# A change to a kernel

A Trainium2 kernel in Tile for eight cores. Each change is traced through the code before it is run; then its result is given, and at the end why.

## The inputs

From the reference program:

~~~python
kernel_name = 'mk_adj_ffn_d2_adj_r2_d70013'
~~~

The reference program's inputs, by name, type and shape, before any split over the cores:

~~~text
x: bfloat16 [128, 64, 128]
adj: bfloat16 [64, 64]
L0_gnn_W1: bfloat16 [128, 128]
L0_gnn_b1: bfloat16 [128]
L0_gnn_W2: bfloat16 [128, 128]
L0_gnn_b2: bfloat16 [128]
L0_ffn_Wg: bfloat16 [128, 8]
L0_ffn_bg: bfloat16 [8]
L0_ffn_W1: bfloat16 [8, 128, 512]
L0_ffn_b1: bfloat16 [8, 512]
L0_ffn_W2: bfloat16 [8, 512, 128]
L0_ffn_b2: bfloat16 [8, 128]
L1_gnn_Wg0: bfloat16 [128, 128]
L1_gnn_bg0: bfloat16 [128]
L1_gnn_Wg1: bfloat16 [128, 128]
L1_gnn_bg1: bfloat16 [128]
L1_gnn_Wih: bfloat16 [4, 512, 128]
L1_gnn_Whh: bfloat16 [4, 512, 128]
L1_gnn_bih: bfloat16 [4, 512]
L1_gnn_bhh: bfloat16 [4, 512]
L1_ffn_W1: bfloat16 [128, 512]
L1_ffn_b1: bfloat16 [512]
L1_ffn_Wg: bfloat16 [512, 8]
L1_ffn_bg: bfloat16 [8]
L1_ffn_Wd: bfloat16 [8, 512, 128]
L1_ffn_bd: bfloat16 [8, 128]
~~~

## The kernel

This version passes the check below. Parts that the changes do not touch are left out, as marked.

~~~python
import concourse.bass as bass
from concourse import mybir
F32 = mybir.dt.float32
BF = mybir.dt.bfloat16
F16 = mybir.dt.float16
I32 = mybir.dt.int32
A = mybir.AluOpType
AF = mybir.ActivationFunctionType
X = mybir.AxisListType.X
SC = 15.0
KP = 0.4
N = 64
F1 = 32
class Eig:
    def __init__(self, tc, adj, sb, ps, ps2, bg=None):
        self.tc, self.nc, self.adj, self.sb, self.ps, self.ps2 = tc, tc.nc, adj, sb, ps, ps2
        self.bg = bg
        self.cs = ps2
    def work(self, n=1):
        r = None
        for _ in range(n):
            if self.bg is not None:
                r = next(self.bg, None)
                if r is None:
                    self.bg = None
        return r
    def t(self, shape, dt=F32, name=None):
        pool = self.sb if name[:3] in ("st_", "ct_") or name == "e_TMP" else self.cs
        return pool.tile(shape, dt, name=name)
    def p(self, shape, tag, pool=None, dt=F32):
        tg, bufs = {"cps": ("A", 2), "ccp": ("B", 1), "sps": ("S", 1), "cnt1": ("N", 1), "warm": ("W", 1), "cnt": ("C", 2), "tr": ("C", 2)}[tag]
        t = self.ps.tile([128, 512], F32, name=tag, tag=tg, bufs=bufs)
        return t[0 : shape[0], 0 : shape[1]]
    def consts(self):
        nc = self.nc
        self.zb = self.t([128, 320], BF, name="c_zb")
        nc.vector.memset(self.zb[:], 0.0)
        self.mh = self.t([128, 1], name="c_mh")
        nc.vector.memset(self.mh[:], -0.5)
        ones = self.t([128, 128], name="c_ones")
        nc.vector.memset(ones[:], 1.0)
        idf = self.t([128, 128], name="c_idf")
        nc.gpsimd.affine_select(out=idf[:], in_=ones[:], pattern=[[-1, 128]], compare_op=A.is_equal, fill=0.0, base=0, channel_multiplier=1)
        idb = self.t([128, 128], BF, name="c_idb")
        nc.vector.tensor_copy(idb[:], idf[:])
        self.ones, self.idf, self.idb = ones, idf, idb
        rowi = self.t([128, 64], name="c_rowi")
        nc.gpsimd.iota(rowi[:], pattern=[[1, 64]], base=0, channel_multiplier=0, allow_small_or_imprecise_dtypes=True)
        pid = self.t([128, 1], name="c_pid")
        nc.gpsimd.iota(pid[:], pattern=[[0, 1]], base=0, channel_multiplier=1, allow_small_or_imprecise_dtypes=True)
        self.rowi, self.pidx = rowi, pid
        half = self.t([128, 64], name="c_half")
        nc.gpsimd.memset(half[:], 0.5)
        self.half = half
        self.mh64 = self.t([128, 64], name="c_mh64")
        nc.gpsimd.memset(self.mh64[:], -0.5)
        kp = self.t([128, 64], name="c_kp")
        kpi = self.t([128, 64], name="c_kpi")
        nc.vector.memset(kp[:], -1.0 / KP)
        nc.vector.memset(kp[:, 0:1], 1.0)
        nc.vector.memset(kpi[:], -KP)
        nc.vector.memset(kpi[:, 0:1], 1.0)
        z = self.t([128, 64], name="c_z")
        nc.vector.memset(z[:], 0.0)
        self.zero = z
        kps = self.t([128, 64], name="c_kps")
        kpis = self.t([128, 64], name="c_kpis")
        nc.vector.tensor_tensor_scan(kps[:], kp[:], z[:], 1.0, A.mult, A.add)
        nc.vector.tensor_tensor_scan(kpis[:], kpi[:], z[:], 1.0, A.mult, A.add)
        self.kps, self.kpis = kps, kpis
        sh = self.t([128, 128], BF, name="c_sh")
        nc.gpsimd.memset(sh[:], 0.0)
        nc.gpsimd.affine_select(out=sh[:], in_=sh[:], pattern=[[-1, 128]], compare_op=A.not_equal, fill=1.0, base=0, channel_multiplier=1)
        nc.gpsimd.affine_select(out=sh[:], in_=sh[:], pattern=[[-1, 128]], compare_op=A.not_equal, fill=-1.0, base=1, channel_multiplier=1)
        self.sh = sh
        fold = self.t([128, 64], BF, name="c_fold")
        nc.vector.tensor_tensor(out=fold[:], in0=idf[:, 0:64], in1=idf[:, 64:128], op=A.add)
        self.fold = fold
        rep = self.t([128, 128], BF, name="c_rep")
        nc.vector.memset(rep[:], 0.0)
        nc.vector.tensor_copy(rep[0:64, 0:64], idf[0:64, 0:64])
        nc.vector.tensor_copy(rep[0:64, 64:128], idf[0:64, 0:64])
        self.rep = rep
        jc = self.t([128, 1], name="c_jc")
        nc.vector.tensor_copy(jc[:], pid[:])
        nc.vector.tensor_scalar(jc[64:128, :], pid[64:128, :], -64.0, None, A.add)
        self.jc = jc
    def setup(self):
        nc = self.nc
        ab = self.ab
        af = self.t([64, 64], name="s_af")
        nc.vector.tensor_copy(af[:], ab[:])
        sps = self.p([128, 64], "cps")
        nc.tensor.matmul(sps[0:64, :], lhsT=ab[:], rhs=self.idb[0:64, 0:64], start=True, stop=False)
        nc.tensor.matmul(sps[0:64, :], lhsT=self.idb[0:64, 0:64], rhs=ab[:], start=False, stop=True)
        S = self.t([64, 64], name="s_S")
        rs = self.t([64, 1], name="s_rs")
        nc.vector.tensor_copy(S[:], sps[0:64, :])
        nc.vector.tensor_reduce(out=rs[:], in_=S[:], axis=X, op=A.add)
        dg = self.t([64, 1], name="s_dg")
        junk = self.t([64, 64], name="s_junk")
        nc.vector.tensor_tensor_reduce(out=junk[:], in0=af[:], in1=self.idf[0:64, 0:64], scale=1.0, scalar=0.0, op0=A.mult, op1=A.add, accum_out=dg[:])
        deg = self.t([64, 1], name="s_deg")
        nc.vector.tensor_tensor(out=deg[:], in0=rs[:], in1=dg[:], op=A.subtract)
        mask = self.t([64, 1], name="s_mask")
        nc.vector.tensor_scalar(mask[:], deg[:], 0.0, None, A.is_gt)
        degc = self.t([64, 1], name="s_degc")
        nc.vector.tensor_scalar(degc[:], deg[:], 1e-30, None, A.max)
        d = self.t([64, 1], name="s_d")
        nc.gpsimd.tensor_tensor(out=d[:], in0=degc[:], in1=self.mh[0:64, :], op=A.pow)
        nc.vector.tensor_tensor(out=d[:], in0=d[:], in1=mask[:], op=A.mult)
        self.filler(14)
        M1 = self.t([64, 64], name="s_M1")
        nc.vector.tensor_scalar(M1[:], S[:], d[:], SC / 2, A.mult, A.mult)
        mps = self.p([128, 64], "cps")
        nc.tensor.matmul(mps[0:64, :], lhsT=M1[:], rhs=self.idf[0:64, 0:64], start=True, stop=True)
        im = self.t([64, 1], name="s_im")
        nc.vector.tensor_scalar(im[:], mask[:], -SC, SC, A.mult, A.add)
        M = self.t([64, 64], name="s_M")
        nc.vector.tensor_scalar(M[:], mps[0:64, :], d[:], None, A.mult)
        nc.vector.scalar_tensor_tensor(out=M[:], in0=self.idf[0:64, 0:64], scalar=im[:], in1=M[:], op0=A.mult, op1=A.add)
        self.M = M
        self.filler(5)
        self.bound = (S, d, im)
    def grid(self):
        nc = self.nc
        S, d, im = self.bound
        ra = self.t([64, 1], name="s_ra")
        nc.vector.tensor_reduce(out=ra[:], in_=S[:], axis=X, op=A.add, apply_absolute_value=True)
        bn = self.t([64, 1], name="s_bn")
        nc.vector.scalar_tensor_tensor(out=bn[:], in0=ra[:], scalar=d[:], in1=d[:], op0=A.mult, op1=A.mult)
        nc.vector.tensor_scalar(bn[:], bn[:], 0.5 * SC * 1.0001, im[:], A.mult, A.add)
        self.bn = bn
    def grid_b(self):
        nc = self.nc
        bn = self.bn
        bps = self.p([128, 64], "cnt1")
        nc.tensor.matmul(bps[:], lhsT=bn[:].to_broadcast([64, 128]), rhs=self.idf[0:64, 0:64], start=True, stop=True)
        self.bps = bps
    def grid_c(self):
        nc = self.nc
        bps = self.bps
        bnd = self.t([128, 1], name="s_bnd")
        nc.vector.tensor_reduce(out=bnd[:], in_=bps[:], axis=X, op=A.max)
        nc.vector.tensor_scalar(bnd[:], bnd[:], KP, None, A.mult)
        self.bnd = bnd
        G = 128 * F1
        lam = self.t([128, F1], name="s_lam")
        nc.gpsimd.iota(lam[:], pattern=[[1, F1]], base=0, channel_multiplier=F1, allow_small_or_imprecise_dtypes=True)
        nc.vector.tensor_scalar(lam[:], lam[:], 2.0 / G, 1.0 / G - 1.0, A.mult, A.add)
        nc.vector.tensor_scalar(lam[:], lam[:], bnd[:], None, A.mult)
        self.lam1 = lam
        pb = self.t([128, F1], name="s_pb")
        nc.gpsimd.iota(pb[:], pattern=[[1, F1]], base=0, channel_multiplier=0, allow_small_or_imprecise_dtypes=True)
        nc.vector.tensor_scalar(pb[:], pb[:], 2.0 / (G * F1), 1.0 / (G * F1), A.mult, A.add)
        self.probe = pb
    def lanczos(self):
        nc = self.nc
        w = F1
        RC = self.t([64, 64], name="l_RC")
        AL = self.t([128, 64], name="l_AL")
        S = self.t([128, 64], name="l_S")
        IS = self.t([128, 64], name="l_IS")
        nal = self.t([128, 64], name="t_nal")
        b = self.t([128, 64], name="t_b")
        B = self.t([64, 64], name="l_B")
        nc.vector.tensor_copy(B[:], self.M[:])
        nc.vector.tensor_copy(RC[:, 0:1], self.idf[0:64, 0:1])
        R = [self.t([128, 64], name="l_R%d" % i) for i in range(2)]
        nc.vector.memset(R[0][:], 0.0)
        nc.vector.memset(R[0][:, 0:1], 1.0)
        nc.vector.memset(S[:, 0:1], KP * KP)
        nc.vector.memset(IS[:, 0:1], 1.0)
        junk = self.t([128, 64], name="l_junk")
        nac = [self.t([64, 1], name="l_nac%d" % i) for i in range(2)]
        rs = [self.t([64, 1], name="l_rs%d" % i) for i in range(2)]
        nc.gpsimd.memset(rs[1][:], 0.0)
        P = self.t([128, (N + 1) * w], name="st_Pa")
        Sg = self.t([128, (N + 1) * w], BF, name="ct_sa")
        Sp = self.t([128, N * w], BF, name="ct_pa")
        LA = [self.t([128, w], name="l_LA%d" % i) for i in range(2)]
        UU = [self.t([128, w], name="l_UU%d" % i) for i in range(2)]
        T2 = [self.t([128, w], name="l_T2%d" % i) for i in range(2)]
        v = lambda i: P[:, i * w : (i + 1) * w]
        nc.gpsimd.memset(v(0), 1.0)
        self.RC, self.AL, self.S, self.IS, self.nal, self.b = RC, AL, S, IS, nal, b
        CH = 8
        lu = None
        def grid_step(k):
            nc.scalar.activation(out=nal[:, k : k + 1], in_=AL[:, k : k + 1], func=AF.Copy, scale=-KP)
            la = LA[k % 2]
            nc.scalar.activation(out=la[:] if k else v(1), in_=self.lam1[:], func=AF.Identity, bias=nal[:, k : k + 1])
            if k > 0:
                nc.scalar.activation(out=b[:, k - 1 : k], in_=S[:, k : k + 1], func=AF.Copy, scale=IS[:, k - 1 : k])
                nc.scalar.activation(out=UU[k % 2][:], in_=v(k - 1), func=AF.Copy, scale=b[:, k - 1 : k])
                nc.gpsimd.tensor_tensor(out=T2[k % 2][:], in0=la[:], in1=v(k), op=A.mult)
                nc.gpsimd.tensor_tensor(out=v(k + 1), in0=T2[k % 2][:], in1=UU[k % 2][:], op=A.subtract)
            if k % CH == CH - 1:
                c = k - CH + 1
                a = c + 1 if c else 0
                nc.scalar.activation(out=Sg[:, a * w : (c + CH + 1) * w], in_=P[:, a * w : (c + CH + 1) * w], func=AF.Sign)
                nc.gpsimd.tensor_tensor(out=Sp[:, c * w : (c + CH) * w], in0=Sg[:, c * w : (c + CH) * w], in1=Sg[:, (c + 1) * w : (c + CH + 1) * w], op=A.mult)
        cnt = None
        def grid_count(c):
            for i in range(c, c + CH):
                nc.tensor.matmul(cnt[:], lhsT=self.idb[:], rhs=Sp[:, i * w : (i + 1) * w], start=(i == 0), stop=(i == N - 1))
        def lu_op():
            if lu is not None:
                next(lu, None)
        for k in range(N):
            if k == 34:
                lu = self.ludet()
            Rk, Rn = R[k % 2], R[(k + 1) % 2]
            if k > 0:
                sps = self.p([128, 1], "sps")
                nc.tensor.matmul(sps[:], lhsT=RC[:, k : k + 1].to_broadcast([64, 128]), rhs=RC[:, k : k + 1], start=True, stop=True)
                lu_op()
                nc.vector.reciprocal(IS[:, k : k + 1], sps[:])
                nc.scalar.activation(out=S[:, k : k + 1], in_=sps[:], func=AF.Copy, scale=KP * KP)
            cps = self.p([128, 64], "cps")
            nc.tensor.matmul(cps[:], lhsT=RC[:, k : k + 1].to_broadcast([64, 128]), rhs=B[:], start=True, stop=True)
            if k < N - 1:
                ccp = self.p([64, 1], "ccp")
                nc.tensor.matmul(ccp[:], lhsT=B[:], rhs=RC[:, k : k + 1], start=True, stop=True)
            lu_op()
            nc.vector.tensor_tensor_reduce(out=junk[:], in0=Rk[:], in1=cps[:], scale=IS[:, k : k + 1], scalar=0.0, op0=A.mult, op1=A.add, accum_out=AL[:, k : k + 1])
            if k < N - 1:
                nc.vector.scalar_tensor_tensor(out=nac[k % 2][:], in0=ccp[:], scalar=IS[0:64, k : k + 1], in1=rs[(k + 1) % 2][:], op0=A.mult, op1=A.subtract)
                nc.vector.scalar_tensor_tensor(out=RC[:, k + 1 : k + 2], in0=RC[:, k : k + 1], scalar=AL[0:64, k : k + 1], in1=ccp[:], op0=A.mult, op1=A.subtract)
                nc.vector.scalar_tensor_tensor(out=B[:], in0=Rk[0:64, :], scalar=nac[k % 2][:], in1=B[:], op0=A.mult, op1=A.subtract, reverse1=True)
                nc.vector.scalar_tensor_tensor(out=Rn[:], in0=Rk[:], scalar=AL[:, k : k + 1], in1=cps[:], op0=A.mult, op1=A.subtract)
                nc.scalar.activation(out=rs[k % 2][:], in_=RC[:, k : k + 1], func=AF.Copy, scale=IS[0:64, k : k + 1])
            if k == 0:
                self.grid()
            if k == 1:
                self.grid_b()
                self.grid_c()
            if k == 3:
                cnt = self.p([128, w], "cnt1")
                grid_step(0)
                grid_step(1)
            if k > 2:
                grid_step(k - 1)
            if k % CH == 3 and k > CH:
                grid_count(k - 3 - CH)
            busy = self.work() if k >= 4 else 0
            if k < N - 1:
                self.filler(4 if busy != 2 else 2)
        grid_step(N - 1)
        grid_count(N - CH)
        self.cnt1 = self.t([128, w], BF, name="e_cnt")
        nc.vector.tensor_scalar(self.cnt1[:], cnt[:], -0.5, 32.0, A.mult, A.add)
        self.lu = lu
    def filler(self, n):
        ps = self.p([128, 320], "warm")
        for _ in range(n):
            self.nc.tensor.matmul(ps[:], lhsT=self.zb[:, 0:128], rhs=self.zb[:], start=True, stop=True)
    def tables(self):
        nc = self.nc
        sqS = self.t([128, 64], name="t_sqS")
        nc.gpsimd.tensor_tensor(out=sqS[:], in0=self.IS[:], in1=self.mh64[:], op=A.pow)
        self.sqS = sqS
        tp = self.t([128, 64], name="t_tp")
        nc.gpsimd.tensor_tensor(out=tp[:], in0=self.kps[:], in1=self.IS[:], op=A.mult)
        self.tp = tp
    def sturm(self, lam, nal, b, w, name):
        nc = self.nc
        P = self.t([128, (N + 1) * w], name="st_P" + name)
        v = lambda i: P[:, i * w : (i + 1) * w]
        nc.vector.memset(v(0), 1.0)
        nc.vector.tensor_scalar(v(1), lam[:], nal[:, 0:1], None, A.add)
        tmp = [self.t([128, w], name="st_t%d_%s" % (i, name)) for i in range(2)]
        for i in range(1, N):
            for _ in range(2):
                next(self.lu, None)
            t = tmp[i % 2]
            nc.vector.scalar_tensor_tensor(out=t[:], in0=lam[:], scalar=nal[:, i : i + 1], in1=v(i), op0=A.add, op1=A.mult)
            nc.vector.scalar_tensor_tensor(out=v(i + 1), in0=v(i - 1), scalar=b[:, i - 1 : i], in1=t[:], op0=A.mult, op1=A.subtract, reverse1=True)
        return P
    def count(self, P, w, lhsT, name):
        nc = self.nc
        cps = self.p([128, w], "cnt")
        Sg = self.t([128, (N + 1) * w], BF, name="ct_s" + name)
        Sp = self.t([128, N * w], BF, name="ct_p" + name)
        CH = 16
        for c in range(0, N, CH):
            a = c + 1 if c else 0
            nc.scalar.activation(out=Sg[:, a * w : (c + CH + 1) * w], in_=P[:, a * w : (c + CH + 1) * w], func=AF.Sign)
            nc.vector.tensor_tensor(out=Sp[:, c * w : (c + CH) * w], in0=Sg[:, c * w : (c + CH) * w], in1=Sg[:, (c + 1) * w : (c + CH + 1) * w], op=A.mult)
            for i in range(c, c + CH):
                nc.tensor.matmul(cps[:], lhsT=lhsT, rhs=Sp[:, i * w : (i + 1) * w], start=(i == 0), stop=(i == N - 1))
        return cps
    def eigenvalues(self):
        nc = self.nc
        w = F1
        G = 128.0 * w
        cnt = self.cnt1
        E = self.t([128, 128], BF, name="e_E")
        c0 = self.t([128, 1], name="e_c0")
        nc.vector.tensor_copy(c0[:], cnt[:, 0:1])
        nc.vector.tensor_scalar(E[:, 0:64], self.rowi[:], c0[:], None, A.is_lt)
        nc.vector.tensor_scalar(E[:, 64:128], self.rowi[:], c0[:], None, A.is_lt)
        dps = self.p([128, w], "cnt")
        nc.tensor.matmul(dps[:], lhsT=self.sh[:], rhs=cnt[:], start=True, stop=True)
        D = self.t([128, w + 1], BF, name="e_D")
        nc.vector.memset(D[:, w : w + 1], 1.0)
        nc.vector.tensor_copy(D[:, 0:w], dps[:])
        rps = self.p([128, w + 1], "cnt")
        nc.tensor.matmul(rps[:], lhsT=E[:], rhs=D[:], start=True, stop=True)
        cm = self.t([128, w], name="e_cm")
# ... lines 311 to 316 left out
        F = 32
        lam = self.t([128, F], name="e_lam2")
        nc.vector.tensor_scalar(lam[:], self.probe[:], pos[:], self.bnd[:], A.add, A.mult)
        nal2 = self.t([128, 64], name="e_nal2")
        b2 = self.t([128, 64], name="e_b2")
# ... lines 322 to 324 left out
        nc.vector.tensor_copy(b2[64:128, 0:63], self.b[64:128, 62::-1])
        P2 = self.sturm(lam, nal2, b2, F, "b")
        c2 = self.count(P2, F, self.rep[:], "b")
        th = self.t([128, 1], name="e_th")
# ... lines 329 to 346 left out
        W = self.t([128, F], name="e_W")
# ... lines 348 to 351 left out
        lj = self.t([128, 1], name="e_lj")
        nc.vector.tensor_tensor_reduce(out=junk[:], in0=W[:], in1=lam[:], scale=1.0, scalar=0.0, op0=A.mult, op1=A.add, accum_out=lj[:])
        self.lj = lj
        PS = self.t([128, 64], name="e_PS")
        TMP = self.t([128, 64 * F], name="e_TMP")
# ... lines 357 to 359 left out
    def vectors(self):
        nc = self.nc
        PS = self.PS
# ... lines 363 to 386 left out
        C = self.t([64, 64], name="v_C")
# ... lines 388 to 390 left out
        V = self.t([64, 64], name="v_V")
# ... lines 392 to 399 left out
    def ludet(self):
# ... lines 401 to 403 left out
        W = self.t([32, 32], name="u_W")
        nc.gpsimd.tensor_tensor(out=W[:], in0=self.RC[0:32, 0:32], in1=rq[:], op=A.mult)
        for _ in range(14):
            yield 1
        rw = [self.t([32, 32], name="u_rw%d" % i) for i in range(2)]
        sc = [self.t([32, 4], name="u_sc%d" % i) for i in range(2)]
        DD = self.t([32, 2], name="u_DD")
        self.DD = DD
        for i in range(1, 32):
            r, s = rw[i % 2], sc[i % 2]
            nc.vector.stream_shuffle(r[:, i:32], W[:, i:32], [i] * 32)
            yield 1
            nc.vector.tensor_scalar(s[:, 0:1], r[:, i : i + 1], 0.0, 2.0, A.is_ge, A.mult)
            yield 1
            if i == 15:
                nc.vector.tensor_scalar(DD[:, 0:1], s[:, 0:1], -1.0, 1.0, A.mult, A.add)
# ... lines 420 to 422 left out
            nc.vector.scalar_tensor_tensor(out=s[:, 1:2], in0=s[:, 0:1], scalar=-1.0, in1=r[:, i : i + 1], op0=A.add, op1=A.add)
            yield 1
            nc.vector.reciprocal(s[:, 2:3], s[:, 1:2])
            yield 1
            nc.vector.scalar_tensor_tensor(out=s[:, 3:4], in0=W[:, i : i + 1], scalar=-1.0, in1=s[:, 2:3], op0=A.mult, op1=A.mult)
            yield 1
            nc.vector.scalar_tensor_tensor(out=W[:, i + 1 : 32], in0=r[:, i + 1 : 32], scalar=s[:, 3:4], in1=W[:, i + 1 : 32], op0=A.mult, op1=A.add)
            yield 1
    def signs(self):
        nc = self.nc
        V = self.V
        dps = self.p([64, 2], "cnt")
        nc.tensor.matmul(dps[:], lhsT=self.ones[0:32, 0:64], rhs=self.DD[:], start=True, stop=True)
        u = self.t([64, 4], name="g_u")
# ... lines 437 to 450 left out
    def transpose(self, src, name):
        nc = self.nc
        ps = self.p([64, 64], "tr")
        nc.tensor.matmul(ps[:], lhsT=src, rhs=self.idf[0:64, 0:64], start=True, stop=True)
        o = self.t([64, 64], name=name)
        nc.vector.tensor_copy(o[:], ps[:])
        return o
    def refine(self):
        nc = self.nc
        RT = self.transpose(self.RC[:], "r_RT")
        CT = self.transpose(self.C[:], "r_CT")
        ups = self.p([64, 64], "tr")
        nc.tensor.matmul(ups[:], lhsT=RT[:], rhs=CT[:], start=True, stop=True)
        U = self.t([64, 64], name="r_U")
# ... lines 465 to 467 left out
        UT = self.t([64, 64], name="r_UT")
# ... lines 469 to 471 left out
        MU = self.t([64, 64], name="r_MU")
        nc.vector.tensor_scalar(MU[:], mps[:], KP, None, A.mult)
        lps = self.p([64, 64], "tr")
        nc.tensor.matmul(lps[:], lhsT=self.lj[0:64, :].to_broadcast([64, 64]), rhs=self.idf[0:64, 0:64], start=True, stop=True)
# ... lines 476 to 490 left out
        E = self.t([64, 64], name="r_E")
# ... lines 492 to 501 left out
    def solve1(self):
        self.filler(8)
        self.setup()
        self.lanczos()
        self.work(1000)
    def solve2(self):
        self.tables()
        self.eigenvalues()
        for _ in self.lu:
            pass
        self.vectors()
        self.signs()
        return self.refine()
T = 8
def input_shard_spec():
    return {"x": (("core_a", "core_b", "hbm"), None, None)}
class Net:
    def __init__(self, tc, ins, out, sb, ps):
        self.tc, self.nc, self.ins, self.out, self.sb, self.ps = tc, tc.nc, ins, out, sb, ps
    def t(self, shape, dt=F32, name=None, bufs=None):
        tg = {"xh2": "xh", "xh3": "xh", "xh4": "xh", "xT": "zT", "zT2": "zT", "zT3": "zT", "xT2": "hT", "s_h1": "hT", "s_y1": "y", "z16b": "z16"}.get(name, name)
        pool = self.sb2 if name in ("H", "ev", "g_o", "xo", "z16", "z16b", "hT", "s_hv") else self.sb
        return pool.tile(shape, dt, name=name, tag=tg, bufs=bufs or 1)
    def pt(self, tag):
        return self.ps.tile([128, 512], F32, name="ps" + tag, tag=tag, bufs=2)
    def load(self):
        nc, ins = self.nc, self.ins
        self.eig = Eig(self.tc, ins["adj"], self.ep, self.ps, self.sb, None)
        self.eig.ab = self.t([64, 64], BF, name="s_ab")
        nc.sync.dma_start(out=self.eig.ab[:], in_=ins["adj"])
        X_ = self.t([128, T, 128], name="X")
        xb = self.t([128, T, 128], BF, name="xb")
# ... lines 534 to 576 left out
    def pre(self):
        nc = self.nc
        idb = self.eig.idb
        wwf = self.t([128, 2, 128], name="wwf")
        nc.gpsimd.tensor_copy(wwf[:], self.ww[:])
        yield 1
        c = self.pt("D")
        nc.tensor.matmul(c[:, 0:69], lhsT=self.cols[0:69, :], rhs=idb[0:69, 0:69], start=True, stop=True)
        col = self.t([128, 69], name="col")
        nc.scalar.copy(out=col[:], in_=c[:, 0:69])
        self.col = col
        self.lb = self.t([128, 16], name="lb")
        nc.gpsimd.tensor_tensor(out=self.lb[:], in0=col[:, 37:53], in1=col[:, 53:69], op=A.add)
        yield 1
        xh = self.t([128, T, 128], name="xh")
        for h in range(2):
            yield from self.ln(self.xb, xh, h, nc.gpsimd)
        xT = self.t([128, T * 128], name="xT")
        y = self.t([128, T, 128], name="y")
        for h in range(2):
            yield from self.tr32(xh, h, [(nc.scalar, xT)])
            p = self.pt("D")
            for t in range(4):
                tt = h * 4 + t
                nc.tensor.matmul(p[:, t * 128 : t * 128 + 128], lhsT=xT[:, tt * 128 : tt * 128 + 128], rhs=wwf[:, 0, :], start=True, stop=True)
                yield 2
            nc.scalar.copy(out=y[:, h * 4 : h * 4 + 4, :], in_=p[:].rearrange("p (t f) -> p t f", f=128))
            yield 1
        self.y, self.wwf, self.xh, self.xT = y, wwf, xh, xT
        self.gwf = self.t([128, 8], name="gwf")
        nc.gpsimd.tensor_copy(self.gwf[:], self.gw[:])
        self.wgf = self.t([128, 2, 128], name="wgf")
        nc.gpsimd.tensor_copy(self.wgf[:], self.wg[:])
        self.b2f = self.t([8, 2, 128], name="b2f")
        nc.gpsimd.tensor_copy(self.b2f[:], self.b2[:])
        ob = self.t([1, 128], BF, name="ob")
        nc.gpsimd.memset(ob[:], 1.0)
        self.ob = ob
        ab = self.eig.ab
        bd = self.t([128, 128], name="bda")
        nc.gpsimd.memset(bd[:], 0.0)
        p = self.pt("D")
        nc.tensor.matmul(p[0:64, 0:64], lhsT=ab[:], rhs=idb[0:64, 0:64], start=True, stop=True)
        nc.scalar.copy(out=bd[0:64, 0:64], in_=p[0:64, 0:64])
        nc.scalar.copy(out=bd[64:128, 64:128], in_=p[0:64, 0:64])
        self.bda = bd
        yield 1
        self.wT = []
        for nm, src in (("wihT", self.wih), ("whhT", self.whh)):
            o = self.t([128, 16, 128], BF, name=nm)
            for g in range(4):
                p = self.pt("D")
                for k in range(4):
                    nc.tensor.matmul(p[:, k * 128 : k * 128 + 128], lhsT=src[:, g * 4 + k, :], rhs=idb[:], start=True, stop=True)
                nc.scalar.copy(out=o[:, g * 4 : g * 4 + 4, :], in_=p[:].rearrange("p (t f) -> p t f", f=128))
                yield 1
            self.wT.append(o)
    def ln(self, x, xh, h, eng=None):
        nc = self.nc
        st = self.t([128, 4, 6], name="ln_st", bufs=2)
        mv = self.t([128, 4, 2], name="ln_mv", bufs=2)
        for t in range(4):
            nc.vector.bn_stats(out=st[:, t, :], in_=x[:, h * 4 + t, :])
            nc.vector.bn_aggr(out=mv[:, t, :], in_=st[:, t, :])
            yield 1
        rs = self.t([128, 4], name="ln_rs", bufs=2)
        nc.gpsimd.tensor_scalar(rs[:], mv[:, :, 1], 1e-5, None, A.add)
        nc.gpsimd.tensor_tensor(out=rs[:], in0=rs[:], in1=self.mhalf[:], op=A.pow)
        for t in range(4):
            (eng or nc.vector).tensor_scalar(xh[:, h * 4 + t, :], x[:, h * 4 + t, :], mv[:, t, 0:1], rs[:, t : t + 1], A.subtract, A.mult)
            yield 1
    def tr32(self, xh, h, outs):
        nc = self.nc
        p = self.pt("D")
        for t in range(4):
            nc.tensor.matmul(p[:, t * 128 : t * 128 + 128], lhsT=xh[:, h * 4 + t, :], rhs=self.eig.idf[:], start=True, stop=True)
            yield 2
        for eng, o in outs:
            if eng is nc.scalar:
                eng.copy(out=o[:, h * 512 : h * 512 + 512], in_=p[:])
            else:
                eng.tensor_copy(o[:, h * 512 : h * 512 + 512], p[:])
        yield 1
    def run(self, g):
        for _ in g:
            pass
    def gnn0(self, up, upT):
        nc = self.nc
        bu = self.t([128, 128], name="bu")
        but = self.t([128, 128], name="but")
        nc.gpsimd.memset(bu[:], 0.0)
        nc.gpsimd.memset(but[:], 0.0)
        nc.vector.tensor_copy(bu[0:64, 0:64], up)
        nc.scalar.copy(out=bu[64:128, 64:128], in_=up)
        nc.vector.tensor_copy(but[0:64, 0:64], upT)
        nc.scalar.copy(out=but[64:128, 64:128], in_=upT)
        hT = self.t([128, T * 128], name="xT2")
        o = self.t([128, T, 128], name="g_o")
        for h in range(2):
            p = self.pt("A")
            for t in range(4):
                nc.tensor.matmul(p[:, t * 128 : t * 128 + 128], lhsT=self.y[:, h * 4 + t, :], rhs=bu[:], start=True, stop=True)
            nc.scalar.activation(out=hT[:, h * 512 : h * 512 + 512], in_=p[:], func=AF.Relu, bias=self.col[:, 0:1])
        for h in range(2):
            p = self.pt("B")
            for t in range(4):
                tt = h * 4 + t
                nc.tensor.matmul(p[:, t * 128 : t * 128 + 128], lhsT=hT[:, tt * 128 : tt * 128 + 128], rhs=self.wwf[:, 1, :], start=True, stop=False)
                nc.tensor.matmul(p[:, t * 128 : t * 128 + 128], lhsT=self.ob[:], rhs=self.rows[:, 0, :], start=False, stop=True)
            nc.vector.tensor_copy(o[:, h * 4 : h * 4 + 4, :], p[:].rearrange("p (t f) -> p t f", f=128))
        for h in range(2):
# ... lines 688 to 692 left out
    def bias_acc(self, w, i):
        nc = self.nc
        wT = self.t([8, T * 128], name="wTt", bufs=1)
        for h in range(2):
            p = self.pt("D")
            for t in range(4):
                nc.tensor.matmul(p[0:8, t * 128 : t * 128 + 128], lhsT=w[:, h * 4 + t, :], rhs=self.eig.idf[:], start=True, stop=True)
            nc.scalar.copy(out=wT[:, h * 512 : h * 512 + 512], in_=p[0:8, :])
        for h in range(2):
# ... lines 702 to 707 left out
    def bc(self, ap):
        return ap.unsqueeze(2).to_broadcast([128, T, 8])
    def ffn0(self):
# ... lines 711 to 739 left out
        for e in range(8):
            H = self.t([128, 4, T * 128], F16, name="H", bufs=2)
# ... lines 742 to 757 left out
    def gnn1(self):
# ... lines 759 to 768 left out
        for l in range(2):
            for h in range(2):
# ... lines 771 to 777 left out
                for t in range(4):
                    nc.tensor.matmul(p[:, t * 128 : t * 128 + 128], lhsT=y[:, h * 4 + t, :], rhs=self.bda[:], start=True, stop=True)
                nc.scalar.activation(out=(hv if l else h1)[:, h * 512 : h * 512 + 512], in_=p[:], func=AF.Relu)
            src = h1
        self.hv = hv
    def lstm(self):
# ... lines 784 to 786 left out
        for p in range(1, 5):
            nw = 64 // p
            nb = 8 if p == 1 else 16
            for b0 in range(0, 16, nb):
                n = nb * nw
                c = None
                hh = None
                for t in range(p):
                    gs = []
                    for g in range(4):
                        if t == 0 and g == 1:
                            gs.append(None)
                            continue
                        ps = self.pt("ABCD"[g])
# ... lines 801 to 803 left out
                        if t > 0:
                            nc.tensor.matmul(ps[:, 0:n], lhsT=whh[:, (p - 1) * 4 + g, :], rhs=hh[:, 0:n], start=False, stop=True)
                        gt = self.t([128, 512], F16 if g != 2 else F32, name="lg%d" % g, bufs=2)
                        k = (p - 1) * 4 + g
                        nc.scalar.activation(out=gt[:, 0:n], in_=ps[:, 0:n], func=AF.Tanh if g == 2 else AF.Sigmoid, bias=self.lb[:, k : k + 1])
                        gs.append(gt)
                    cn = self.t([128, 512], name="lc", bufs=2)
                    nc.vector.tensor_tensor(out=cn[:, 0:n], in0=gs[0][:, 0:n], in1=gs[2][:, 0:n], op=A.mult)
                    if t > 0:
                        cf = self.t([128, 512], name="lcf", bufs=2)
                        nc.vector.tensor_tensor(out=cf[:, 0:n], in0=gs[1][:, 0:n], in1=c[:, 0:n], op=A.mult)
                        nc.vector.tensor_tensor(out=cn[:, 0:n], in0=cn[:, 0:n], in1=cf[:, 0:n], op=A.add)
                    c = cn
                    th = self.t([128, 512], F16, name="lth", bufs=2)
                    nc.scalar.activation(out=th[:, 0:n], in_=c[:, 0:n], func=AF.Tanh)
                    if t < p - 1:
                        hh = self.t([128, 512], F16, name="lhh", bufs=2)
                        nc.vector.tensor_tensor(out=hh[:, 0:n], in0=gs[3][:, 0:n], in1=th[:, 0:n], op=A.mult)
                    else:
                        o = hv[:, b0 : b0 + nb, p - 1 : (nw - 1) * p + p : p]
                        r = lambda a: a[:, 0:n].rearrange("q (b w) -> q b w", w=nw)
                        nc.vector.tensor_tensor(out=o, in0=r(gs[3]), in1=r(th), op=A.mult)
        for h in range(2):
            p = self.pt("A")
            for t in range(4):
                tt = h * 4 + t
                nc.tensor.matmul(p[:, t * 128 : t * 128 + 128], lhsT=self.hv[:, tt * 128 : tt * 128 + 128], rhs=self.eig.idb[:], start=True, stop=True)
            xs = self.X[:, h * 4 : h * 4 + 4, :]
            nc.vector.tensor_tensor(out=xs, in0=xs, in1=p[:].rearrange("p (t f) -> p t f", f=128), op=A.add)
    def ffn1(self):
# ... lines 834 to 838 left out
            self.run(self.tr32(xh, h, [(nc.vector, z16)]))
        H = self.t([128, 4, T * 128], F16, name="H", bufs=2)
        for c in range(4):
            for h in range(2):
                p = self.pt("A")
                nc.tensor.matmul(p[:], lhsT=self.fw1[:, c * 128 : c * 128 + 128], rhs=z16[:, h * 512 : h * 512 + 512], start=True, stop=True)
                nc.scalar.activation(out=H[:, c, h * 512 : h * 512 + 512], in_=p[:], func=AF.Gelu, bias=self.col[:, 33 + c : 34 + c])
        lp = self.pt("D")
        for t in range(T):
            for c in range(4):
                nc.tensor.matmul(lp[:, t * 8 : t * 8 + 8], lhsT=H[:, c, t * 128 : t * 128 + 128], rhs=self.fwg[:, c, :], start=(c == 0), stop=False)
            nc.tensor.matmul(lp[:, t * 8 : t * 8 + 8], lhsT=self.ob[:], rhs=self.r8[:, 1, :], start=False, stop=True)
        lg = self.t([128, T, 8], name="lgb")
        mx = self.t([128, T], name="mxb")
        lv = lp[:, 0:64].rearrange("p (t e) -> p t e", e=8)
        nc.vector.tensor_reduce(out=mx[:], in_=lv, axis=X, op=A.max)
        nc.vector.tensor_tensor(out=lg[:], in0=lv, in1=self.bc(mx[:]), op=A.subtract)
        th = self.t([128, T, 8], name="thb")
        nc.scalar.activation(out=th[:], in_=lg[:], func=AF.Tanh, scale=0.5)
        dn = self.t([128, T, 8], name="dnb")
        nc.vector.tensor_scalar(dn[:], th[:], -1.0, 1.0, A.mult, A.add)
        nc.vector.reciprocal(dn[:], dn[:])
        nc.vector.scalar_tensor_tensor(out=dn[:], in0=th[:], scalar=1.0, in1=dn[:], op0=A.add, op1=A.mult)
        sm = self.t([128, T], name="smb")
        nc.vector.tensor_reduce(out=sm[:], in_=dn[:], axis=X, op=A.add)
        nc.vector.reciprocal(sm[:], sm[:])
        w = self.t([128, T, 8], name="w_e2")
        nc.vector.tensor_scalar(w[:], lg[:], 0.0, None, A.is_ge)
        nc.vector.tensor_tensor(out=w[:], in0=w[:], in1=self.bc(sm[:]), op=A.mult)
        self.bias_acc(w, 1)
        for e in range(8):
            for h in range(2):
                p = self.pt("B")
                for t in range(4):
                    tt = h * 4 + t
                    for c in range(4):
                        nc.tensor.matmul(p[:, t * 128 : t * 128 + 128], lhsT=H[:, c, tt * 128 : tt * 128 + 128], rhs=self.wd[:, e, c, :], start=(c == 0), stop=(c == 3))
                for t in range(4):
                    tt = h * 4 + t
                    nc.vector.scalar_tensor_tensor(out=self.X[:, tt, :] if e < 7 else self.xo[:, tt, :], in0=p[:, t * 128 : t * 128 + 128], scalar=w[:, tt, e : e + 1], in1=self.X[:, tt, :], op0=A.mult, op1=A.add)
    def go(self):
        nc = self.nc
        self.ep = self.tc.tile_pool(name="ep", bufs=1)
        self.load()
        self.mhalf = self.t([128, 4], name="mhalf")
        nc.gpsimd.memset(self.mhalf[:], -0.5)
        self.eig.consts()
        self.eig.bg = self.pre()
        PS = lambda n: self.tc.tile_pool(name=n, bufs=2, space=bass.MemoryType.PSUM)
        with self.ep as self.eig.sb:
            with PS("ps1") as ps:
                self.ps = self.eig.ps = ps
                with self.man():
                    self.eig.solve1()
            ps2 = PS("ps2")
            self.ps = self.eig.ps = ps2.__enter__()
            with self.man():
                up, upT = self.eig.solve2()
        with self.tc.tile_pool(name="sb2", bufs=1) as self.sb2:
            self.rest(up, upT)
        ps2.__exit__(None, None, None)
    def rest(self, up, upT):
        nc = self.nc
        self.gnn0(up, upT)
        self.ffn0()
        self.gnn1()
        self.lstm()
        xo = self.t([128, T, 128], BF, name="xo")
        self.xo = xo
        self.ffn1()
        self.dbg()
        ev = self.t([128, 8, T * 128], BF, name="ev")
        mine = xo[:].rearrange("p t f -> p (t f)")
        with self.tc.collective(replica_groups=[list(range(8))], shared_outs=[ev[:]], sems=1) as cc:
            (recv,) = cc.sems
            cc.remote_dma_broadcast_einops(ev[:], mine, remote_sem=recv, repeat="R p f -> S p R f")
            cc.wait_inc(recv, 16, acquire=[ev[:]])
        ov = self.out.rearrange("(r t b) n f -> r (b n) t f", r=8, b=2)
        q = [nc.sync, nc.scalar, nc.gpsimd]
        for r in range(8):
            q[r % 2].dma_start(out=ov[r], in_=ev[:, r, :].rearrange("p (t f) -> p t f", f=128))
    def man(self):
        E = mybir.EngineType
        return self.tc.manual_schedule(engines={E.PE, E.DVE, E.Activation, E.Pool})
    def dbg(self):
        pass
def kernel(tc, ins, outs):
    nc = tc.nc
    with tc.tile_pool(name="sb", bufs=1) as sb:
        full = lambda v: v[tuple(slice(None) for _ in v.shape)]
        Net(tc, {k: full(v) for k, v in ins.items()}, full(outs[0]), sb, None).go()
~~~

## The check

Each version is built for the chip and then run in the instruction-level simulator with its race detector on. The run must end, and the outputs must be finite and agree with the reference within bounds. A version can fail by a data race, a semaphore race, a deadlock, NaN or inf, wrong values, a read of memory that it has not written, or a refusal by the build. The simulator fills memory that was never written with NaN and refuses most reads of bytes that still belong to an earlier tile. Tile gives a tile its slot at its first write; tiles of one tag take their slots in the order in which the code first writes them, while other ready work may be reordered; a deadlock over slots is found when the kernel is built.

## Change 1, to the kernel above

~~~diff
--- before.py
+++ after.py
@@ -1,3 +1,4 @@
+import itertools
 import concourse.bass as bass
 from concourse import mybir
 F32 = mybir.dt.float32
@@ -125,35 +126,36 @@
     def grid(self):
         nc = self.nc
         S, d, im = self.bound
+        G = 128 * F1
         ra = self.t([64, 1], name="s_ra")
+        bn = self.t([64, 1], name="s_bn")
+        bnd = self.t([128, 1], name="s_bnd")
+        lam0 = self.t([128, F1], name="s_lam0")
+        lam = self.t([128, F1], name="s_lam")
+        pb = self.t([128, F1], name="s_pb")
+        nc.gpsimd.iota(lam0[:], pattern=[[1, F1]], base=0, channel_multiplier=F1, allow_small_or_imprecise_dtypes=True)
+        nc.gpsimd.iota(pb[:], pattern=[[1, F1]], base=0, channel_multiplier=0, allow_small_or_imprecise_dtypes=True)
+        nc.gpsimd.tensor_scalar(lam0[:], lam0[:], 2.0 / G, 1.0 / G - 1.0, A.mult, A.add)
+        nc.gpsimd.tensor_scalar(pb[:], pb[:], 2.0 / (G * F1), 1.0 / (G * F1), A.mult, A.add)
+        self.probe = pb
         nc.vector.tensor_reduce(out=ra[:], in_=S[:], axis=X, op=A.add, apply_absolute_value=True)
-        bn = self.t([64, 1], name="s_bn")
-        nc.vector.scalar_tensor_tensor(out=bn[:], in0=ra[:], scalar=d[:], in1=d[:], op0=A.mult, op1=A.mult)
-        nc.vector.tensor_scalar(bn[:], bn[:], 0.5 * SC * 1.0001, im[:], A.mult, A.add)
-        self.bn = bn
-    def grid_b(self):
-        nc = self.nc
-        bn = self.bn
+        yield 1
+        nc.gpsimd.tensor_tensor(out=bn[:], in0=ra[:], in1=d[:], op=A.mult)
+        nc.gpsimd.tensor_tensor(out=bn[:], in0=bn[:], in1=d[:], op=A.mult)
+        nc.gpsimd.tensor_scalar(bn[:], bn[:], 0.5 * SC * KP * 1.0001, None, A.mult)
+        nc.gpsimd.tensor_scalar(im[:], im[:], KP, None, A.mult)
+        nc.gpsimd.tensor_tensor(out=bn[:], in0=bn[:], in1=im[:], op=A.add)
+        yield 1
+        yield 1
         bps = self.p([128, 64], "cnt1")
         nc.tensor.matmul(bps[:], lhsT=bn[:].to_broadcast([64, 128]), rhs=self.idf[0:64, 0:64], start=True, stop=True)
-        self.bps = bps
-    def grid_c(self):
-        nc = self.nc
-        bps = self.bps
-        bnd = self.t([128, 1], name="s_bnd")
+        yield 2
         nc.vector.tensor_reduce(out=bnd[:], in_=bps[:], axis=X, op=A.max)
-        nc.vector.tensor_scalar(bnd[:], bnd[:], KP, None, A.mult)
+        yield 1
         self.bnd = bnd
-        G = 128 * F1
-        lam = self.t([128, F1], name="s_lam")
-        nc.gpsimd.iota(lam[:], pattern=[[1, F1]], base=0, channel_multiplier=F1, allow_small_or_imprecise_dtypes=True)
-        nc.vector.tensor_scalar(lam[:], lam[:], 2.0 / G, 1.0 / G - 1.0, A.mult, A.add)
-        nc.vector.tensor_scalar(lam[:], lam[:], bnd[:], None, A.mult)
+        nc.vector.tensor_scalar(lam[:], lam0[:], bnd[:], None, A.mult)
         self.lam1 = lam
-        pb = self.t([128, F1], name="s_pb")
-        nc.gpsimd.iota(pb[:], pattern=[[1, F1]], base=0, channel_multiplier=0, allow_small_or_imprecise_dtypes=True)
-        nc.vector.tensor_scalar(pb[:], pb[:], 2.0 / (G * F1), 1.0 / (G * F1), A.mult, A.add)
-        self.probe = pb
+        yield 1
     def lanczos(self):
         nc = self.nc
         w = F1
@@ -201,6 +203,8 @@
                 nc.scalar.activation(out=Sg[:, a * w : (c + CH + 1) * w], in_=P[:, a * w : (c + CH + 1) * w], func=AF.Sign)
                 nc.gpsimd.tensor_tensor(out=Sp[:, c * w : (c + CH) * w], in0=Sg[:, c * w : (c + CH) * w], in1=Sg[:, (c + 1) * w : (c + CH + 1) * w], op=A.mult)
         cnt = None
+        gs = gc = 0
+        self.lam1 = None
         def grid_count(c):
             for i in range(c, c + CH):
                 nc.tensor.matmul(cnt[:], lhsT=self.idb[:], rhs=Sp[:, i * w : (i + 1) * w], start=(i == 0), stop=(i == N - 1))
@@ -230,24 +234,25 @@
                 nc.vector.scalar_tensor_tensor(out=B[:], in0=Rk[0:64, :], scalar=nac[k % 2][:], in1=B[:], op0=A.mult, op1=A.subtract, reverse1=True)
                 nc.vector.scalar_tensor_tensor(out=Rn[:], in0=Rk[:], scalar=AL[:, k : k + 1], in1=cps[:], op0=A.mult, op1=A.subtract)
                 nc.scalar.activation(out=rs[k % 2][:], in_=RC[:, k : k + 1], func=AF.Copy, scale=IS[0:64, k : k + 1])
-            if k == 0:
-                self.grid()
-            if k == 1:
-                self.grid_b()
-                self.grid_c()
-            if k == 3:
-                cnt = self.p([128, w], "cnt1")
-                grid_step(0)
-                grid_step(1)
-            if k > 2:
-                grid_step(k - 1)
+            if self.lam1 is not None and gs < k:
+                if gs == 0:
+                    cnt = self.p([128, w], "cnt1")
+                grid_step(gs)
+                gs += 1
+                if gs < k and k % 2:
+                    grid_step(gs)
+                    gs += 1
+            fill = 4
             if k % CH == 3 and k > CH:
                 grid_count(k - 3 - CH)
             busy = self.work() if k >= 4 else 0
             if k < N - 1:
-                self.filler(4 if busy != 2 else 2)
-        grid_step(N - 1)
-        grid_count(N - CH)
+                self.filler({2: fill - 2, 3: fill - 3}.get(busy, fill))
+        while gs < N:
+            grid_step(gs)
+            gs += 1
+            if gs % CH == 0:
+                grid_count(gs - CH)
         self.cnt1 = self.t([128, w], BF, name="e_cnt")
         nc.vector.tensor_scalar(self.cnt1[:], cnt[:], -0.5, 32.0, A.mult, A.add)
         self.lu = lu
@@ -629,7 +634,7 @@
                 for k in range(4):
                     nc.tensor.matmul(p[:, k * 128 : k * 128 + 128], lhsT=src[:, g * 4 + k, :], rhs=idb[:], start=True, stop=True)
                 nc.scalar.copy(out=o[:, g * 4 : g * 4 + 4, :], in_=p[:].rearrange("p (t f) -> p t f", f=128))
-                yield 1
+                yield 3
             self.wT.append(o)
     def ln(self, x, xh, h, eng=None):
         nc = self.nc
@@ -637,6 +642,8 @@
         mv = self.t([128, 4, 2], name="ln_mv", bufs=2)
         for t in range(4):
             nc.vector.bn_stats(out=st[:, t, :], in_=x[:, h * 4 + t, :])
+            yield 1
+        for t in range(4):
             nc.vector.bn_aggr(out=mv[:, t, :], in_=st[:, t, :])
             yield 1
         rs = self.t([128, 4], name="ln_rs", bufs=2)
@@ -883,7 +890,7 @@
         self.mhalf = self.t([128, 4], name="mhalf")
         nc.gpsimd.memset(self.mhalf[:], -0.5)
         self.eig.consts()
-        self.eig.bg = self.pre()
+        self.eig.bg = itertools.chain(self.eig.grid(), self.pre())
         PS = lambda n: self.tc.tile_pool(name=n, bufs=2, space=bass.MemoryType.PSUM)
         with self.ep as self.eig.sb:
             with PS("ps1") as ps:
~~~

### Trace

1. The hunks in order.
   - Import of `itertools`.
   - `grid`, `grid_b` and `grid_c` become one generator `grid()`. It touches `s_ra`, `s_bn`, `s_bnd`, the new `s_lam0`, `s_lam`, `s_pb`, in-place `s_im`, and PSUM tag "N" through "cnt1". Several Vector operations move to GpSimd.
   - `lanczos` gains `gs = gc = 0` and `self.lam1 = None`.
   - In the k loop, the grid calls at k == 0, 1, 3 and `grid_step(k - 1)` are replaced by a counter `gs`. Filler counts change. The tail becomes a `while gs < N` loop with its own `grid_count`.
   - `pre` yields 3 in place of 1 after each weight transpose group.
   - `ln` is split into a loop of `bn_stats` and a loop of `bn_aggr`.
   - `bg` becomes `itertools.chain(self.eig.grid(), self.pre())`.

2. New generator, names and timing. `self.eig.grid()` is only created in `go`; its body runs at the first `next`. `work()` is called under `busy = self.work() if k >= 4 else 0`, after `setup()` has set `self.bound = (S, d, im)`. So S, d and im exist. `lam0` and `pb` are written by iota before their `tensor_scalar`, and `ra` is written by the reduce before the GpSimd product reads it. `self.zb`, `self.idf` and `self.p` come from earlier code. This part reads nothing unwritten.

3. Are the new GpSimd operands legal? `ra`, `d`, `bn`, `im`, `lam0` and `pb` are all SBUF tiles. The Trainium skill's page on PSUM says GpSimd cannot touch PSUM; the one PSUM operand here, `bps`, is read by `nc.vector.tensor_reduce` and written by TensorE. No PSUM operand reaches GpSimd.

4. Does the scaling still agree? Before: bound = max(0.5·SC·1.0001·ra·d·d + im)·KP. Now: `bn` is multiplied by `0.5 * SC * KP * 1.0001`, `im` by KP, and they are added. KP is 0.4, positive, so the maximum commutes with it. `im` has already been used by `M` in `setup`, and the write in place is ordered after that read by Tile. The arithmetic is the same up to rounding.

5. PSUM tag "N" has one buffer. `bps` is written at one `next` and read by the `bnd` reduce at the following one. `cnt` is a second tile of that tag, first written by the first `grid_count` matmul, later in the code than the reduce. The slot passes on without a cycle.

6. When does `lam1` become non-None? One `next` per trip from k = 4:
   - k = 4: iotas, scales, reduce, `yield 1`.
   - k = 5: the five GpSimd operations, `yield 1`.
   - k = 6: the bare second `yield 1`.
   - k = 7: the `bps` matmul, `yield 2`.
   - k = 8: the `bnd` reduce, `yield 1`.
   - k = 9: `lam` and `self.lam1 = lam`, `yield 1`.

   The grid test stands above `self.work()` in the body, so `if self.lam1 is not None and gs < k` is first true at k = 10.

7. Trips of the counter.
   - k = 10: gs == 0, `cnt` is taken, `grid_step(0)`, gs = 1. k is even, so there is no second step.
   - k = 11: `grid_step(1)`, then `gs < k and k % 2` holds, `grid_step(2)`, gs = 3.
   - After an odd k the value is 3 + 1.5·(k − 11) until it meets k: k = 13 gives 6, k = 15 gives 9, k = 17 gives 12, k = 19 gives 15, k = 27 gives 27.
   - From there one step per trip, gs = k, so k = 63 ends with gs = 63.

   The inputs of each step exist: `grid_step(gs)` needs `AL[:, gs]`, `S[:, gs]` and `IS[:, gs - 1]`, with gs ≤ k − 1 at each call.

8. Does the counting follow the same counter? The retained line is `if k % CH == 3 and k > CH: grid_count(k - 3 - CH)`, still keyed to k. In the old code `grid_step(k - 1)` had run by then, so at k = 11 steps 0 to 10 were done and chunk 0, finished by step 7, was in `Sp`. Now at k = 11 the call is `grid_count(0)`, and gs is 3: only steps 0, 1 and 2 have been issued.

9. What does `grid_count(0)` read? Its matmuls take `rhs=Sp[:, i * w : (i + 1) * w]` for i = 0 to 7, that is columns 0 to 255. The only writer is the GpSimd product in `grid_step`, guarded by `if k % CH == CH - 1`. For chunk 0 it runs in `grid_step(7)`. After k = 13 gs is 6, k = 14 performs step 6, and k = 15 performs steps 7 and 8, so the writer appears at k = 15. Four trips earlier, eight matmuls read `ct_pa`.

10. Could another write have filled `Sp`? `Sp = self.t([128, N * w], BF, name="ct_pa")` is not followed by any memset; only `v(0)` of `P` is set. The tile has had no write at all at k = 11, and therefore no slot of its own yet. Could Tile move the reads behind the write? It orders accesses by the sequence in which the code issues them, and here the read comes first; solve1 is also under `manual_schedule` with PE and Pool listed. The later write would be made to wait for the reads, not the reverse.

11. The next count. At k = 19, `grid_count(8)` reads columns of steps 8 to 15, while gs is 15, so step 15, the writer of that chunk, has not been issued. It is a second unwritten read. At k = 27, `grid_count(16)` needs step 23 and gs is 27: good. Trips 35, 43, 51 and 59 are good as well. The tail runs `grid_step(63)`, gs = 64, then `grid_count(56)`, so the chunk list is complete, and only chunks 0 and 8 are read too early. The name `gc` is set to 0 and never used, so nothing postpones the counts.

12. The remaining hunks. In `ln`, `st` and `mv` have slices per t, so all four `bn_stats` before all four `bn_aggr` keep every write ahead of its read. `yield 3` only maps to `filler(1)` through `3: fill - 3`; `2: fill - 2` gives 2 as before. The six extra yields at the head of the chain, and eight more in `ln`, delay `pre`, but `self.work(1000)` drains it inside `solve1`. New SBUF growth is `s_lam0`, 128 bytes per partition.

13. Weighing. The early read of `ct_pa` at k = 11 does not depend on any schedule; it follows from the loop counters alone. It is met before any effect on values: NaN in `cnt` would only be a consequence of it. A complaint of the build about a tile without a slot would be the same fault seen earlier. The forecast is a failure by reading memory that no instruction has written.

Verdict before the run: it reads memory that it has not written, or goes out of bounds (chance of passing: 3 in 100).

### Result

The version read memory that it had not written, or went out of bounds.

~~~text
concourse.bass_interp.WorkerFailure: Worker process crashed during simulation: 1 (exit code 1), 2 (exit code 1), 3 (exit code 1), 4 (exit code 1), 5 (exit code 1), 6 (exit code 1), 7 (exit code 1), 8 (exit code 1)
Worker 1 raised RuntimeError: Attempt to read data for sbuf tensor ct_pa_287 (id: 70) accessed memory that's uninitialized
(The other workers' errors are in this exception's `raised`, and on stderr.)
~~~

## Trying a fix

Steps 8 to 11 of the trace found this fault: the message's `ct_pa_287` is `Sp`, first read by `grid_count(0)` at k = 11 with `gs` at 3, and again too early at k = 19 with `gs` at 15. The repair keys the count to `gs` through the unused `gc`.

~~~diff
--- before.py
+++ after.py
@@ -244,6 +244,7 @@
                     gs += 1
             fill = 4
-            if k % CH == 3 and k > CH:
-                grid_count(k - 3 - CH)
+            if gs >= gc + CH + 3:
+                grid_count(gc)
+                gc += CH
             busy = self.work() if k >= 4 else 0
             if k < N - 1:
~~~

Counts now fall at k = 17, 22, 27, 35, 43, 51 and 59, with `gs` at 12, 19, 27, 35, 43, 51 and 59, so each chunk's writer is issued before its matmuls. That covers chunks 0 to 48; the tail counts 56 once, keeping one start and one stop. No tile is added. A fault in the moved GpSimd work or in the shifted order of `pre` could still have been hidden, but none shows in the printed lines. Chance of passing: 90 in 100.

The patched version passed the check.

The run confirms that counts keyed to `gs` through `gc` remove the uninitialized read, and that the moved GpSimd work and the shifted order of `pre` pass with it; the patched version was not run on a chip. The patch cures the fault. It keeps the rest of the change and gives up only the early count trips, k = 11 and 19, now 17 and 22.

## Why change 1 failed

The deciding rule comes from the code and the message: a reader issued before its only writer is not held behind it. Before the change, `grid_step(k - 1)` ran steps 0 to 10 by k = 11, so one index drove both the writer and the reader, and the count keyed to `k` was safe.

A chip would be harmed: the matmuls would add whatever SBUF held into `cnt`.

The trace in hindsight. Steps 6 to 9 decided it: `lam1` set at k = 9, gs = 3 at k = 11, and the writer of columns 0 to 255 at k = 15; all three recount correctly. Step 11's second early read recounts too, though the failing run stopped before it could show; the patched version lacks it, since it counts chunk 8 only from gs = 19. Step 13's doubt whether the build would object first is settled: the program was built, and the simulator raised the error. Step 10's view of Tile's ordering agrees with the result.

To carry over. When a producer is moved from the loop index to its own progress counter, check for every consumer still keyed to the loop index that the producer has issued what it reads, by running both counters through each consumption until the producer has caught up. Where it lags, key the consumer to the progress counter or delay it until the producer is ahead.
